# A change to a kernel

A Trainium2 kernel in Tile for eight cores. Each change is traced through the code before it is run; then its result is given, and at the end why.

## The inputs

From the reference program:

~~~python
kernel_name = 'mk_adj_preln_d1_adj_r2_c908dc'
_drawn_inputs = setup_float32
def setup_float32(seed: int=0):
    np.random.seed(seed)
    _w = jnp.asarray
    def _rec_inputs():
        import jax
        import jax.numpy as jnp
        _gk = jax.random.key(0)
        x = -8.776e-05 + 1 * jax.random.normal(jax.random.fold_in(_gk, 1), (10000, 128), jnp.float32)
        _a = jax.random.bernoulli(jax.random.fold_in(_gk, 2), 0.0002, (10000, 10000))
        _a = jnp.logical_or(_a, jnp.eye(10000, dtype=bool))
        _af = _a.astype(jnp.float32)
        _af = _af * jax.random.uniform(jax.random.fold_in(_gk, 3), (10000, 10000), jnp.float32, 0.05, 1)
        adj = _af
        return (x, adj)
    x, adj = _rec_inputs()
    def _L0_gnn_setup():
        import jax, jax.numpy as jnp
        import numpy as np
        N_USER = 10000
        N_ITEM = 10000
        HID = 128
        key = jax.random.key(0)
        k1, k2, k3, k4, k5, k6, k7 = jax.random.split(key, 7)
        scale = 1.0 / np.sqrt(HID)
        return {'user_feat': jax.random.normal(k1, (N_USER, HID), dtype=jnp.float32), 'item_feat': jax.random.normal(k2, (N_ITEM, HID), dtype=jnp.float32), 'adj': jax.random.uniform(k3, (N_USER, N_ITEM), dtype=jnp.float32), 'W_item': jax.random.uniform(k4, (HID, HID), dtype=jnp.float32, minval=-scale, maxval=scale), 'b_item': jax.random.uniform(k5, (HID,), dtype=jnp.float32, minval=-scale, maxval=scale), 'W_user': jax.random.uniform(k6, (HID, HID), dtype=jnp.float32, minval=-scale, maxval=scale), 'b_user': jax.random.uniform(k7, (HID,), dtype=jnp.float32, minval=-scale, maxval=scale)}
    _L0_gnn_all = _L0_gnn_setup()
    _L0_gnn_in = {k: v for k, v in _L0_gnn_all.items() if k in ('item_feat', 'W_item', 'b_item', 'W_user', 'b_user')}
    del _L0_gnn_all
    return {'x': x, 'adj': adj, 'L0_gnn_item_feat': _L0_gnn_in['item_feat'], 'L0_gnn_W_item': _L0_gnn_in['W_item'], 'L0_gnn_b_item': _L0_gnn_in['b_item'], 'L0_gnn_W_user': _L0_gnn_in['W_user'], 'L0_gnn_b_user': _L0_gnn_in['b_user']}
def setup_float32(seed=0):
    import zlib
    import numpy as np
    out = dict(_drawn_inputs(seed))
    spreads = {}
    factors = {}
    for name, (base, spread) in spreads.items():
        noise = np.random.default_rng([zlib.crc32(name.encode()), seed]).standard_normal(out[name].shape)
        drawn = base * np.exp(spread * noise) if base else spread * noise
        out[name] = jnp.asarray(drawn.astype(out[name].dtype))
    for name, factor in factors.items():
        out[name] = (out[name] * factor).astype(out[name].dtype)
    return out
def setup_inputs():
    return {k: jnp.asarray(v).astype(jnp.bfloat16) for k, v in setup_float32(0).items()}
~~~

## The kernel

This version passes the check below.

~~~python
from concourse import bass, mybir, masks
from concourse.libnrt import CoreAddress, get_dma_mask_from_physical
from concourse.replica_groups import logical_to_physical_core_id
BF = mybir.dt.bfloat16
F32 = mybir.dt.float32
U32 = mybir.dt.uint32
AF = mybir.ActivationFunctionType
OP = mybir.AluOpType
E = mybir.EngineType
GROUP = [list(range(8))]
P = 128
R0 = 1152
R = 1264
NT = 10
SEQ = [0, 1, 2, 3, 4, 5, 8, 9, 6, 7]
NNAT = 6
LAST_SPLIT = [(20, 30), (30, 36), (36, 40)]
def input_shard_spec():
    return {"L0_gnn_item_feat": (("core_b", "hbm"), None)}
def peer(arm, rank):
    phys = logical_to_physical_core_id(arm.logical - arm.logical % 8 + rank, arm.node_id_4)
    to = CoreAddress.from_physical(phys)
    same = phys == arm.pa.phys
    return to, (0xFFFF if same else get_dma_mask_from_physical(arm.pa.phys, phys))
def kernel(tc, ins, outs):
    nc = tc.nc
    adj, x, out = ins["adj"], ins["x"], outs[0]
    feat = ins["L0_gnn_item_feat"]
    pid = nc.sync.partition_id()
    with (
        tc.sbuf_pool(name="const", bufs=1) as cp,
        tc.sbuf_pool(name="tr", bufs=6) as trp,
        tc.psum_pool(name="ps", bufs=2) as psp,
        tc.psum_pool(name="pso", bufs=4) as pso,
        tc.manual_schedule(engines={E.SP, E.DVE, E.Activation, E.PE}),
    ):
        fl = cp.tile([P, 10, 2 * P], BF, name="fl")
        wi = cp.tile([P, P], BF, name="wi")
        wu = cp.tile([P, P], BF, name="wu")
        bias = cp.tile([P, P], BF, name="bias")
        bi = cp.tile([P, P], BF, name="bi")
        ident = cp.tile([P, P], BF, name="ident")
        ones = cp.tile([P, P], BF, name="ones")
        eps = cp.tile([P, 1], F32, name="eps")
        xs = cp.tile([P, NT, P], BF, name="xs")
        natl = [cp.tile([P, 4, 64 * (b - a)], BF, name=f"natl{a}") for a, b in LAST_SPLIT]
        nat = [cp.tile([P, 4, 1280], BF, name=f"nat{i}") for i in range(NNAT)]
        nc.scalar.dma_start(out=fl[:, 0:5, :], in_=feat[0:1280, :].rearrange("(q p e) f -> p q (e f)", p=P, e=2))
        nc.scalar.dma_start(out=wi[:], in_=ins["L0_gnn_W_item"][:, :])
        nc.scalar.dma_start(out=fl[:, 5:9, :], in_=feat[1280:2304, :].rearrange("(q p e) f -> p q (e f)", p=P, e=2))
        masks.make_identity(nc, ident[:])
        nc.vector.memset(ones[:], 0.0)
        nc.vector.memset(ones[0:1, :], 1.0)
        nc.vector.memset(eps[:], 1e-5)
        warm = cp.tile([P, 1], F32, name="warm")
        nc.vector.memset(fl[96:128, 9, :], 0.0)
        nc.vector.memset(bias[:], 0.0)
        nc.vector.memset(xs[:, 8:10, :], 0.0)
        nc.scalar.dma_start(out=fl[0:98, 9, :], in_=feat[2304:2500, :].rearrange("(p e) f -> p (e f)", e=2))
        nc.scalar.dma_start(out=bi[:], in_=ins["L0_gnn_b_item"][:].rearrange("(o f) -> o f", o=1).broadcast_to([P, P]))
        nc.scalar.activation(warm[:], eps[:], AF.Sqrt)
        nc.gpsimd.dma_start(out=bias[0:1, :], in_=ins["L0_gnn_b_user"][:].rearrange("(o f) -> o f", o=1))
        nc.gpsimd.dma_start(out=wu[:], in_=ins["L0_gnn_W_user"][:, :])
        first = nc.s_assert_within(nc.sync.snap(R * pid - (R - R0) * ((pid + 7) // 8)), 0, 10000 - R,
                                   skip_runtime_bounds_check_because="partition_id is in range(8)")
        def x_load():
            nc.sync.dma_start(out=xs[:, 0:8, :].rearrange("p (s e) f -> p s (e f)", e=2),
                              in_=x[bass.ds(first, 1024), :].rearrange("(s p e) f -> p s (e f)", p=P, e=2))
            nc.sync.dma_start(out=xs[0:120, 8:10, :].rearrange("p e f -> p (e f)"),
                              in_=x[bass.ds(first + 1024, 240), :].rearrange("(p e) f -> p (e f)", e=2))
        nrag = cp.tile([P, 2, 2560], BF, name="nrag")
        nc.gpsimd.memset(nrag[:].bitcast(U32), 0)
        nc.gpsimd.memset(natl[-1][:, :, 2500 - 64 * LAST_SPLIT[-1][0]:], 0.0)
        for i in range(1, NNAT, 2):
            nc.gpsimd.memset(nat[i][:, :, 1220:1280], 0.0)
        pwarm = psp.tile([P, 4, P], F32, name="ph")
        for k in range(28):
            nc.tensor.matmul(pwarm[:, 0, :], lhsT=ones[:], rhs=ones[:], start=True, stop=True)
        wT = cp.tile([P, 2, P], BF, name="wT")
        pw = psp.tile([P, 4, P], BF, name="ptr")
        nc.tensor.transpose(pw[:, 0, :], wi[:], ident[:])
        nc.scalar.copy(wT[:, 0, :], pw[:, 0, :])
        hl = cp.tile([P, 20, P], BF, name="hl")
        fT = cp.tile([P, 20, P], BF, name="fT")
        flv = fl[:].rearrange("p q (e f) -> p (q e) f", e=2)
        hcopies = []
        pts = {}
        def f_transposes(g):
            pts[g] = psp.tile([P, 4, P], BF, name="ptr")
            for k in range(4):
                nc.tensor.transpose(pts[g][:, k, :], flv[:, 4 * g + k, :], ident[:])
            nc.scalar.copy(fT[:, 4 * g:4 * g + 4, :], pts[g][:])
        f_transposes(0)
        for g in range(5):
            if g < 4:
                f_transposes(g + 1)
            ph = psp.tile([P, 4, P], F32, name="ph")
            for k in range(4):
                u = 4 * g + k
                nc.tensor.matmul(ph[:, k, :], lhsT=fT[:, u, :], rhs=wT[:, 0, :], start=True, stop=True)
            hcopies.append(nc.vector.tensor_tensor(hl[:, 4 * g:4 * g + 4, :], ph[:],
                                                   bi[:].rearrange("p (o f) -> p o f", o=1).broadcast_to([P, 4, P]),
                                                   OP.add))
        hs = [cp.tile([P, 4, 10 * P], BF, name=f"hs{i}") for i in range(2)]
        every = cp.tile([P, 7, 5, 2 * P], BF, name="every")
        osb = cp.tile([P, NT, P], BF, name="osb")
        uT = cp.tile([P, NT, P], BF, name="uT")
        un = cp.tile([P, NT, P], BF, name="un")
        st = cp.tile([P, NT, 6], F32, name="st")
        mv = cp.tile([P, NT, 2], F32, name="mv")
        rstd = cp.tile([P, NT], F32, name="rstd")
        nmr = cp.tile([P, NT], F32, name="nmr")
        def user_branch():
            for t in range(NT):
                nc.vector.bn_stats(st[:, t, :], xs[:, t, :])
            for t in range(NT):
                nc.vector.bn_aggr(mv[:, t, :], st[:, t, :])
            nc.scalar.activation(rstd[:], mv[:, :, 1], AF.Sqrt, bias=eps[:], scale=1.0)
            nc.vector.reciprocal(rstd[:], rstd[:])
            nc.vector.scalar_tensor_tensor(nmr[:], mv[:, :, 0], -1.0, rstd[:], OP.mult, OP.mult)
            for t in range(NT):
                nc.scalar.activation(un[:, t, :], xs[:, t, :], AF.Identity, bias=nmr[:, t:t + 1],
                                     scale=rstd[:, t:t + 1])
        def user_transposes():
            pw = psp.tile([P, 4, P], BF, name="ptr")
            nc.tensor.transpose(pw[:, 0, :], wu[:], ident[:])
            nc.scalar.copy(wT[:, 1, :], pw[:, 0, :])
            for t0 in range(0, NT, 4):
                n = min(4, NT - t0)
                pt = psp.tile([P, 4, P], BF, name="ptr")
                for k in range(n):
                    nc.tensor.transpose(pt[:, k, :], un[:, t0 + k, :], ident[:])
                nc.scalar.activation(uT[:, t0:t0 + n, :], pt[:, 0:n, :], AF.Relu)
        def hblk(q, e):
            o = (2 * (q % 20 // 4) + e) * P
            return hs[q // 20][:, q % 4, o:o + P]
        pos = {}
        def dep(later, earlier):
            tc.add_manual_dep(later.ins, earlier.ins.name,
                              mybir.DependencyInfo(mybir.DependencyClass.Sync, mybir.DependencyReason.DATA))
        gates = {(0, 1, 0): [4]}
        def load(t, hf):
            s, eo = t // 2, t % 2
            n = nat[(2 * SEQ.index(t) + hf) % NNAT]
            tr = trp.tile([P, 20, 4, 64], BF, name="tr")
            parts = [(20 * hf, 20 * hf + 20, n)]
            if t == SEQ[-1] and hf == 1:
                parts = [(qa, qb, natl[i]) for i, (qa, qb) in enumerate(LAST_SPLIT)]
            for qa, qb, n in parts:
                w = min(64 * qb, 2500) - 64 * qa
                rows = adj[bass.ds(first + 256 * s, 256 if s < 4 else 192), :]
                rows = rows.rearrange("(m e) (a j) -> e m a j", e=2, a=4)[eo][:, :, 64 * qa:64 * qa + w]
                for bl in range(4 if s < 4 else 3):
                    d = nc.sync.dma_start(out=n[:, bl, 0:w],
                                          in_=rows[32 * bl:32 * bl + 32].rearrange("r a j -> a r j"),
                                          **({"cond": pid > 0} if s == 4 and bl == 2 else {}))
                    for h in gates.get((t, hf, bl), []):
                        dep(d, hcopies[h])
                ql = qa - 20 * hf
                nq = qb - qa
                nbl = 4 if s < 4 else 3
                nc.vector.transpose(
                    tr[:, ql:ql + nq, 0:nbl].bitcast(U32).rearrange("p q b r -> p b q r"),
                    n[:, 0:nbl, 0:64 * nq].bitcast(U32).rearrange("p b (q r) -> p b q r", r=32))
                if s == 4:
                    nc.vector.transpose(
                        tr[:, ql:ql + nq, 3].bitcast(U32),
                        nrag[:, eo, 64 * qa:64 * qb].bitcast(U32).rearrange("p (q r) -> p q r", r=32))
            return tr
        def ragged_load():
            rows = adj[bass.ds(first + 1216, 48), :].rearrange("(m e) (a j) -> a m e j", e=2, a=4)
            for a in range(4):
                nc.sync.dma_start(out=nrag[32 * a:32 * a + 24, :, 0:2500], in_=rows[a], cond=pid > 0)
        def mms(t, hf, tr):
            if hf == 0:
                pos[t] = pso.tile([P, P], F32, name="po")
            po = pos[t][:]
            for ql in range(20):
                q = hf * 20 + ql
                trv = tr[:, ql, :, :].rearrange("p b (r e) -> p (b r) e", e=2)
                for e in range(2):
                    nc.tensor.matmul(po, lhsT=trv[:, :, e], rhs=hblk(q, e), start=(q == 0 and e == 0), stop=False)
            if hf == 1 and t > 0:
                umm(t)
        def umm(t):
            nc.tensor.matmul(pos[t][:], lhsT=uT[:, t, :], rhs=wT[:, 1, :], start=False, stop=False)
            nc.tensor.matmul(pos[t][:], lhsT=ones[:], rhs=bias[:], start=False, stop=True)
        with tc.collective(replica_groups=GROUP, shared_outs=[hs[0][:], hs[1][:], every[:]], sems=7) as cc:
            for arm in tc.SwitchCoreId([E.Pool], n=128):
                me = arm.logical % 8
                k = me % 4
                for hf in range(2):
                    xf = []
                    for i in range(4):
                        dsts = []
                        for r in range(me - k, me - k + 4):
                            to, m = peer(arm, r)
                            assert m == 0xFFFF
                            dsts.append(bass.Dst(hs[hf][32 * k:32 * k + 32, i, :], rid=to.rid, pnc=to.pnc,
                                                 write_sem=cc.sems[hf].sem))
                        src = hl[32 * i:32 * i + 32, 10 * hf:10 * hf + 10, :].rearrange("p u f -> p (u f)")
                        xf.append(bass.RemoteDMATransfer(dma_engine_mask=0xF << (4 * i), srcs=[src], dsts=dsts))
                    cc.remote_dma_fused(xf)
            for hf in range(2):
                cc.wait_inc(cc.sems[hf], 64, acquire=[hs[hf][:]])
            def epi(t):
                nc.vector.scalar_tensor_tensor(osb[:, t, :], pos.pop(t)[:], 0.0, xs[:, t, :], OP.max, OP.add)
                s = t // 2
                last = s == SEQ[-1] // 2
                if t % 2 == 0 and not last:
                    return
                t0 = t if last else t - 1
                sem = cc.sems[2 + s]
                n = P if s < 4 else 120
                r0 = 256 * s
                r1 = min(r0 + 256, R0)
                own = out[r0:r1, :].rearrange("(p e) f -> p (e f)", e=2)
                dst = out[R0:, :].rearrange("(k i) f -> i k f", k=7)[r0:r0 + 2 * n]
                dst = dst.rearrange("(p e) k f -> p k (e f)", e=2)
                mine = osb[0:(r1 - r0) // 2, 2 * s:2 * s + 2, :].rearrange("p e f -> p (e f)")
                theirs = every[0:n, :, s, :]
                for arm in tc.SwitchCoreId([E.Pool], n=128):
                    me = arm.logical % 8
                    total = sum(bin(peer(arm, r)[1]).count("1") for r in range(1, 8))
                    if me > 0:
                        to, m = peer(arm, 0)
                        cc.remote_dma(every[0:n, me - 1, s, P * (t0 % 2):P * (t % 2 + 1)],
                                      osb[0:n, t0:t + 1, :].rearrange("p e f -> p (e f)"),
                                      remote_sem=sem, pid=to.pnc, routing_id=to.rid, dma_engine_mask=m)
                    elif not last:
                        nc.gpsimd.dma_start(out=own, in_=mine)
                        cc.wait_inc(sem, total, acquire=[every[:, :, s, :]])
                        nc.gpsimd.dma_start(out=dst, in_=theirs)
                    elif t % 2 == 1:
                        cc.wait_inc(sem, total * 2, acquire=[every[:, :, s, :]])
                if last and t % 2 == 1:
                    for arm in tc.SwitchCoreId([E.SP], n=128):
                        if arm.logical % 8 == 0:
                            nc.sync.dma_start(out=own, in_=mine)
                            nc.sync.dma_start(out=dst, in_=theirs)
            due = {}
            for i, t in enumerate(SEQ[:-1]):
                due.setdefault(2 * i + 2 + max(0, 3 - i), []).append(t)
            trs = [load(0, 0)]
            x_load()
            trs.append(load(0, 1))
            user_branch()
            mms(0, 0, trs[0])
            mms(0, 1, trs[1])
            user_transposes()
            umm(0)
            for i in range(2, 2 * NT):
                if i == 9:
                    ragged_load()
                tr = load(SEQ[i // 2], i % 2)
                mms(SEQ[i // 2], i % 2, tr)
                for t in due.get(i, []):
                    epi(t)
            epi(SEQ[-1])
~~~

## The check

Each version is built for the chip and then run in the instruction-level simulator with its race detector on. The run must end, and the outputs must be finite and agree with the reference within bounds. A version can fail by a data race, a semaphore race, a deadlock, NaN or inf, wrong values, a read of memory that it has not written, or a refusal by the build. The simulator fills memory that was never written with NaN and refuses most reads of bytes that still belong to an earlier tile. Tile gives a tile its slot at its first write; tiles of one tag take their slots in the order in which the code first writes them, while other ready work may be reordered; a deadlock over slots is found when the kernel is built.

## Change 1, to the kernel above

~~~diff
--- before.py
+++ after.py
@@ -12,9 +12,9 @@
 R0 = 1152
 R = 1264
 NT = 10
-SEQ = [0, 1, 2, 3, 4, 5, 8, 9, 6, 7]
+SEQ = [0, 1, 8, 9, 2, 3, 4, 5, 6, 7]
 NNAT = 6
-LAST_SPLIT = [(20, 30), (30, 36), (36, 40)]
+LAST_SPLIT = [(20, 32), (32, 40)]
 def input_shard_spec():
     return {"L0_gnn_item_feat": (("core_b", "hbm"), None)}
 def peer(arm, rank):
@@ -26,7 +26,6 @@
     nc = tc.nc
     adj, x, out = ins["adj"], ins["x"], outs[0]
     feat = ins["L0_gnn_item_feat"]
-    pid = nc.sync.partition_id()
     with (
         tc.sbuf_pool(name="const", bufs=1) as cp,
         tc.sbuf_pool(name="tr", bufs=6) as trp,
@@ -45,9 +44,12 @@
         xs = cp.tile([P, NT, P], BF, name="xs")
         natl = [cp.tile([P, 4, 64 * (b - a)], BF, name=f"natl{a}") for a, b in LAST_SPLIT]
         nat = [cp.tile([P, 4, 1280], BF, name=f"nat{i}") for i in range(NNAT)]
-        nc.scalar.dma_start(out=fl[:, 0:5, :], in_=feat[0:1280, :].rearrange("(q p e) f -> p q (e f)", p=P, e=2))
+        nc.sync.dma_start(out=fl[:, 0:5, :], in_=feat[0:1280, :].rearrange("(q p e) f -> p q (e f)", p=P, e=2))
         nc.scalar.dma_start(out=wi[:], in_=ins["L0_gnn_W_item"][:, :])
         nc.scalar.dma_start(out=fl[:, 5:9, :], in_=feat[1280:2304, :].rearrange("(q p e) f -> p q (e f)", p=P, e=2))
+        pid = nc.sync.partition_id()
+        first = nc.s_assert_within(nc.sync.snap(R * pid - (R - R0) * ((pid + 7) // 8)), 0, 10000 - R,
+                                   skip_runtime_bounds_check_because="partition_id is in range(8)")
         masks.make_identity(nc, ident[:])
         nc.vector.memset(ones[:], 0.0)
         nc.vector.memset(ones[0:1, :], 1.0)
@@ -57,12 +59,10 @@
         nc.vector.memset(bias[:], 0.0)
         nc.vector.memset(xs[:, 8:10, :], 0.0)
         nc.scalar.dma_start(out=fl[0:98, 9, :], in_=feat[2304:2500, :].rearrange("(p e) f -> p (e f)", e=2))
+        nc.scalar.activation(warm[:], eps[:], AF.Sqrt)
         nc.scalar.dma_start(out=bi[:], in_=ins["L0_gnn_b_item"][:].rearrange("(o f) -> o f", o=1).broadcast_to([P, P]))
-        nc.scalar.activation(warm[:], eps[:], AF.Sqrt)
         nc.gpsimd.dma_start(out=bias[0:1, :], in_=ins["L0_gnn_b_user"][:].rearrange("(o f) -> o f", o=1))
         nc.gpsimd.dma_start(out=wu[:], in_=ins["L0_gnn_W_user"][:, :])
-        first = nc.s_assert_within(nc.sync.snap(R * pid - (R - R0) * ((pid + 7) // 8)), 0, 10000 - R,
-                                   skip_runtime_bounds_check_because="partition_id is in range(8)")
         def x_load():
             nc.sync.dma_start(out=xs[:, 0:8, :].rearrange("p (s e) f -> p s (e f)", e=2),
                               in_=x[bass.ds(first, 1024), :].rearrange("(s p e) f -> p s (e f)", p=P, e=2))
@@ -159,9 +159,11 @@
                 ql = qa - 20 * hf
                 nq = qb - qa
                 nbl = 4 if s < 4 else 3
-                nc.vector.transpose(
-                    tr[:, ql:ql + nq, 0:nbl].bitcast(U32).rearrange("p q b r -> p b q r"),
-                    n[:, 0:nbl, 0:64 * nq].bitcast(U32).rearrange("p b (q r) -> p b q r", r=32))
+                i = 2 * SEQ.index(t) + hf
+                for b0, b1 in ([(0, nbl)] if i < 2 * NT - 3 else [(k, k + 1) for k in range(nbl)]):
+                    nc.vector.transpose(
+                        tr[:, ql:ql + nq, b0:b1].bitcast(U32).rearrange("p q b r -> p b q r"),
+                        n[:, b0:b1, 0:64 * nq].bitcast(U32).rearrange("p b (q r) -> p b q r", r=32))
                 if s == 4:
                     nc.vector.transpose(
                         tr[:, ql:ql + nq, 3].bitcast(U32),
@@ -250,7 +252,7 @@
             user_transposes()
             umm(0)
             for i in range(2, 2 * NT):
-                if i == 9:
+                if i == 3:
                     ragged_load()
                 tr = load(SEQ[i // 2], i % 2)
                 mms(SEQ[i // 2], i % 2, tr)
~~~

### Trace

1. The diff, in order.
   - `SEQ` moves tiles 8 and 9 from positions 6 and 7 to positions 2 and 3. This alters `nat` slots, `due`, the order of `po` tiles and of epilogues.
   - `LAST_SPLIT` goes from three parts to two, altering the `natl` tiles.
   - `pid` and `first` are computed later and earlier respectively, now together after the feature loads.
   - The first `fl` load moves from the Activation queue to the SP queue.
   - The `warm` activation and the `bi` load swap places.
   - The transposes of the last three loads (`i >= 17`) go one block at a time.
   - `ragged_load()` moves from `i == 9` to `i == 3`.

2. `SEQ` and slots. The slot is `nat[(2 * SEQ.index(t) + hf) % NNAT]` with NNAT = 6.
   - Tile 0: slots 0, 1. Tile 1: slots 2, 3.
   - Tile 8, position 2: indices 4, 5, slots 4, 5.
   - Tile 9, position 3: indices 6, 7, slots 0, 1.
   - Tile 2: indices 8, 9, slots 2, 3. Tile 7, position 9: index 18, slot 0; index 19 uses `natl`.
   - Odd slots still receive every hf = 1 load, so the zeroed columns 1220:1280 fall where w = 2500 - 1280 = 1220 ends.

3. What does the load of tile 8 write? Here s = 4 and eo = 0. `rows` has 192 rows, 96 per parity, so `range(3)` gives blocks 0, 1 and 2. Block 2 carries `{"cond": pid > 0} if s == 4 and bl == 2`. On core 0 the condition is false and `n[:, 2, 0:w]` is not loaded. The transpose is not conditional: with nbl = 3 and index 4 below 17, it reads `n[:, 0:3, 0:64 * nq]`, block 2 included.

4. Does something else write block 2 of that slot on core 0? The candidates are listed by name.
   - `nat[4]` is allocated in the bufs = 1 pool `const` with its own name.
   - The memsets are `for i in range(1, NNAT, 2): nc.gpsimd.memset(nat[i][:, :, 1220:1280], 0.0)`, reaching slots 1, 3 and 5 only.
   - Earlier loads are tiles 0 and 1, slots 0 to 3. No load uses slot 4 before index 4.
   - `nrag` is a separate tile and feeds only `tr[:, ..., 3]`.
   So on core 0 the bytes of `nat[4][:, 2, 0:1280]` have no writer before the transpose at index 4. For index 5, `nat[5][:, 2, 0:1220]` has none either; only its last 60 columns are zero.

5. Was this covered under the former order? There tile 8 stood at position 6: indices 12, 13, slots 0, 1; tile 9 took 14, 15, slots 2, 3. Those slots had been filled in all four blocks by tiles 0 and 1 and again at indices 6 to 9. Core 0 therefore read stale but written finite values, which landed in output partitions it never stores. In the new order tile 9 (slots 0, 1) retains that cover through tile 0; tile 8 loses it.

6. Consequence. The transpose moves the unwritten NaN fill as U32 into `tr[:, :, 2]` on core 0. The matmul takes `trv` with columns `(b r)`, so block 2 becomes output partitions 64 to 95 of `po`. `mine` stores `osb[0:(1152-1024)//2]`, 64 partitions, so these rows would not reach `out`. The fault is nonetheless a read of never-written memory. It does not depend on timing.

7. `LAST_SPLIT`. The parts are (20, 32) and (32, 40). Widths are 768 and 512, together 1280 as before. Part one loads w = 2048 - 1280 = 768. Part two loads w = 2500 - 2048 = 452; the memset begins at 2500 - 64·32 = 452. Every column is covered.

8. Is `pid` or `first` used before definition? `x_load`, `load` and `ragged_load` are all called after both lines. The `fl` load on SP writes `fl[:, 0:5, :]`, disjoint from the 5:9 and 9 pieces, and Tile tracks its readers. `warm` still reads `eps` after its memset.

9. Per-block transposes. For indices 17, 18, 19 the tiles are 6 and 7, so s = 3 and nbl = 4. Slices k:k+1 cover blocks 0 to 3, and the width 64·nq matches the destination's nq·32 U32 words per block. The local `i` does not disturb the comprehension's own `i`. The s = 4 branch is not reached there.

10. `ragged_load` at i = 3 precedes load index 4, the first reader of `nrag`. `nrag` is zeroed whole on Pool beforehand, and its DMA is a tracked later writer, so core 0 reads zeros in block 3.

11. Epilogues and `po` slots. `due` gives tile 0 at 5, tile 1 at 6, tile 8 at 7, tile 9 at 8, tile 2 at 10. Before `epi(9)` at i = 8, `mms(2, 0)` allocates the fifth `po`; tile 0 was consumed at i = 5. Four buffers suffice. At t = 9, s = 4 is not last: core 0 stores 64 partitions and waits `total` on `cc.sems[6]`; the peers send 120 partitions each once. `last` is still s = 3, awaiting 2·total for two sends per peer. Counts agree.

12. Ranking. Only steps 3 to 6 leave a fault. It is met by core 0 at index 4 on every schedule. The NaN in `tr` is its later effect; the earlier event is the unconditional transpose over unwritten `nat[4][:, 2]`. The forecast is failure by reading memory never written, with NaN on the way as the nearest alternative label.

Verdict before the run: it reads memory that it has not written, or goes out of bounds (chance of passing: 4 in 100).

### Result

The version read memory that it had not written, or went out of bounds.

~~~text
concourse.bass_interp.WorkerFailure: Worker process crashed during simulation: 1 (exit code 1)
Worker 1 raised RuntimeError: Attempt to read data for sbuf tensor nat4_123 (id: 21) accessed memory that's partially uninitialized
~~~

## Trying a fix

Steps 3 to 5 found this: `nat4_123` is `nat[4]`, first filled at index 4 without block 2 where `pid > 0` is false. The message does not map worker 1 (id 21 is the tensor) to a core. Both `nat[4]` and `nat[5]` need initial bytes there; zeroing them preserves the new `SEQ`.

~~~diff
--- before.py
+++ after.py
@@ -74,4 +74,6 @@
         for i in range(1, NNAT, 2):
             nc.gpsimd.memset(nat[i][:, :, 1220:1280], 0.0)
+        nc.gpsimd.memset(nat[4][:, 2, :], 0.0)
+        nc.gpsimd.memset(nat[5][:, 2, 0:1220], 0.0)
         pwarm = psp.tile([P, 4, P], F32, name="ph")
         for k in range(28):
~~~

Both transposes of tile 8 now read written bytes on every core: zeros where the conditional load is skipped, loaded rows elsewhere. Tile 9 keeps tile 0's bytes. The conditional DMA is ordered after the memset, as for `nrag`. No tile or semaphore count is added, and the Pool memsets depend on nothing from SP. What remains is a fault hidden behind the early stop, such as in the one-block transposes or the earlier epilogue of tiles 8 and 9. Chance of passing: 88 in 100.

The patched version passed the check.

The passing run confirms that with zeros in block 2 of both slots the reported read is gone and no second fault shows; a chip was not tried. The patch removes the reported read by writing the missing bytes and keeps the whole change. By the code the stored output is the same without it, so on this point it only quiets the check. The other cores' block 2 loads of tile 8 also wait for the memsets. Dropping `cond` from that load is another place to mend. The `nat[5]` line was not tested alone.

## Why change 1 failed

The rule, that written bytes must precede a read, is the simulator's. Before the change the former slots' earlier loads met it. A chip would read leftover bytes. As matmul is `lhsT.T @ rhs`, they reach only output partitions 64 to 95, while core 0 stores (1152 − 1024)//2 = 64 partitions of that pair and sends none. By the code only the checker objects (not run on a chip).

The trace in hindsight. The cause was reached. Steps 3 and 4 decided it, and step 5 correctly names the former cover.

Step 2 is false in "Odd slots still receive every hf = 1 load": index 19 is an hf = 1 load and goes to `natl`, so nine of the ten do. Step 1 is false in "now together after the feature loads": the load of `fl[0:98, 9, :]` still comes after `pid` and `first`, so they follow two of the three; nothing turns on it.

Step 6's move of the NaN fill into `tr` was not seen, since the simulation stopped at the read. Step 12's "met by core 0" follows from `cond`, which is false only on core 0; the message gives only a worker number. The patched version keeps the new `SEQ` and `ragged_load()` at `i == 3`, and its pass agrees with steps 7 to 11 on the other hunks.

To carry over. When a reordering moves a tile to another rotating buffer, check every conditional load into that buffer: if its reader is unconditional, some earlier writer must have filled those bytes through the same buffer tile (as `nat[i]` here) on the core that skips the load, or the simulator can refuse the read.
